# A change to a kernel

A Trainium2 kernel in raw Bass. Each change is traced through the code before it is run; then its result is given, and at the end why.

## The inputs

The reference program's inputs, by name, type and shape:

~~~text
x: float32 [8, 64, 512]
ctx_1024: float32 [8, 1601, 512]
mask_SxS2_ik0: int32 [64, 1601]
L0_xattn_Wq: float32 [512, 512]
L0_xattn_Wk: float32 [512, 512]
L0_xattn_Wv: float32 [512, 512]
L0_xattn_gru_wih: float32 [1536, 512]
L0_xattn_gru_whh: float32 [1536, 512]
L0_xattn_gru_bih: float32 [1536]
L0_xattn_gru_bhh: float32 [1536]
L0_xattn_slot_norm_w: float32 [512]
L0_xattn_input_norm_w: float32 [512]
L0_attn_ln_w: float32 [512]
L0_attn_ln_b: float32 [512]
L0_attn_A_log: float32 [512, 16]
L0_attn_B_mat: float32 [512, 16]
L0_attn_C_mat: float32 [512, 16]
L0_attn_D_vec: float32 [512]
L0_attn_out_w: float32 [512, 512]
L0_attn_out_b: float32 [512]
L0_attn_ln2_w: float32 [512]
L0_attn_ln2_b: float32 [512]
L0_attn_ffn1_w: float32 [2048, 512]
L0_attn_ffn1_b: float32 [2048]
L0_attn_ffn2_w: float32 [512, 2048]
L0_attn_ffn2_b: float32 [512]
L0_ffn_conv_w: float32 [512, 512, 3]
L0_ffn_conv_b: float32 [512]
L0_ffn_wqkv: float32 [1536, 512]
L0_ffn_bqkv: float32 [1536]
L0_ffn_wo: float32 [512, 512]
L0_ffn_bo: float32 [512]
L0_ffn_ln1_g: float32 [512]
L0_ffn_ln1_b: float32 [512]
L0_ffn_gate_w: float32 [512, 8]
L0_ffn_gate_b: float32 [8]
L0_ffn_w1: float32 [8, 512, 2048]
L0_ffn_b1: float32 [8, 2048]
L0_ffn_w2: float32 [8, 2048, 512]
L0_ffn_b2: float32 [8, 512]
L0_ffn_ln2_g: float32 [512]
L0_ffn_ln2_b: float32 [512]
L1_xattn_Wq: float32 [512, 512]
L1_xattn_bq: float32 [512]
L1_xattn_Wk: float32 [512, 512]
L1_xattn_bk: float32 [512]
L1_xattn_Wv: float32 [512, 512]
L1_xattn_bv: float32 [512]
L1_xattn_Wo: float32 [512, 512]
L1_xattn_bo: float32 [512]
L1_attn_Wq: float32 [512, 512]
L1_attn_bq: float32 [512]
L1_attn_Wk: float32 [512, 512]
L1_attn_bk: float32 [512]
L1_attn_Wv: float32 [512, 512]
L1_attn_bv: float32 [512]
L1_attn_Wo: float32 [512, 512]
L1_attn_bo: float32 [512]
L1_ffn_router_w: float32 [512, 8]
L1_ffn_w1: float32 [8, 512, 2048]
L1_ffn_w2: float32 [8, 2048, 512]
~~~

## The kernel

This version passes the check below. Parts that the changes do not touch are left out, as marked.

~~~python
import numpy as np
import concourse.bass as bass
from concourse import mybir
from contextlib import ExitStack, contextmanager
FP32, BF16, I32 = mybir.dt.float32, mybir.dt.bfloat16, mybir.dt.int32
FP32R = mybir.dt.float32r
ALU, ACT, AX = mybir.AluOpType, mybir.ActivationFunctionType, mybir.AxisListType
B, S, D = 8, 64, 512
T = B * S
P = 128
KC = D // P
M = 1601
MT = -(-M // P)
MP = MT * P
MLAST = M - (MT - 1) * P
HALF = [(0, 6), (6, MT - 6)]
H, HD = 16, 32
# ... lines 18 to 20 left out
CAP = T // E_
N_STATE = 16
RING = 4
MB = MP // 4
NEG = -1e30
AHEAD = 100
S1_TILES = ["wq", "wk", "wv"] + [f"{w}{g}" for g in (0, 2, 1) for w in ("whh", "wih")]
SMALL = [f"s1.{n}" for n in S1_TILES]
SMALL += ["s2.out"] + [f"s2.{w}{j}" for j in range(FS) for w in ("ffn1_", "ffn2_")]
SMALL += [f"s3.conv{k}" for k in range(3)] + ["s3.wq", "s3.wk", "s3.wv", "s3.wo"]
SMALL += ["s4.wq", "s4.wk", "s4.wv", "s4.wo", "s5.wq", "s5.wk", "s5.wv", "s5.wo"]
AT = {n: i for i, n in enumerate(SMALL)}
# ... lines 33 to 39 stand in the diff
    _n += _w
NVEC = _n
ROWS = [("gate_b", 8), ("bv3", D), ("bv4", D), ("bv5", D), ("iota_slot", D), ("iota_e", 4 * E_), ("in_last", 1)]
RAT, _n = {}, 0
for _k, _w in ROWS:
    RAT[_k] = _n
    _n += _w
NROW = _n
# ... lines 48 to 50 left out
        self.at, self.per = {}, {}
# ... lines 52 to 60 left out
    def step(self, name=None, by=1):
        return self.load(self.own_key, name, by)
    def same(self, name, other=None):
        self.new.at[name] = self.new.at[other] if other else (self.own_key, self.count[self.own_key], self.inside)
    def done(self, name, back=0):
        key, n, loop = self.marks.at.get(name, (self.own_key, 1, None))
        per, reps = self.marks.per.get((loop, key), (0, 1))
        if loop is None:
            return self.sems[key], n
        if loop == self.inside:
            assert n - per * back >= 0, (name, n, per)
            return self.sems[key], n - per * back + self.i * per
        return self.sems[key], n + per * (reps - 1)
# ... lines 74 to 81 left out
        self.new.at[name] = (key, self.count[key], loop)
    def own(self):
        n = self.count.get(self.own_key, 0)
        if self.inside is not None:
            n = n + self.i * self.marks.per.get((self.inside, self.own_key), (0, 1))[0]
        return self.sems[self.own_key], n
    @contextmanager
    def loop(self, eng, name, reps):
        before = dict(self.count)
# ... lines 91 to 104 left out
def build(nc, marks, new, t, stages=(1, 2, 3, 4, 5, 6)):
    ctx = ExitStack()
    with ctx:
        address = {}
        def sb(name, shape, dt=FP32):
            address[name] = nc.sbuf_base
            return ctx.enter_context(nc.sbuf_tensor(name, shape, dt))
        def part(name, of, k=0, n=D):
            return nc.alloc_sbuf_tensor_at(name, [P, KC, n], FP32R, offset=address[of] + round(4 * k * KC * D))
        X = sb("X", [P, KC, T])
        TS = [sb(f"T{k}", [P, KC, T]) for k in range(6)]
        ring = [sb(f"ring{s}", [P, KC, D]) for s in range(RING)]
        RA, RB, RC = (sb(n, [P, MT * D]) for n in ("RA", "RB", "RC"))
        n0 = HALF[0][1]
# ... lines 119 to 129 left out
        rows = sb("rows", [P, NROW])
# ... lines 131 to 135 left out
        rstd = sb("rstd", [P, T])
# ... lines 137 to 141 left out
        maskneg = sb("maskneg", [P, MP], BF16)
# ... lines 143 to 148 left out
        CL = [part("C_low0", "RA", 0, n0 * P), part("C_low1", "RA", n0 * P / D, HALF[1][1] * P)]
        CH = [part("C_high0", "T4", 0, n0 * P), part("C_high1", "T0", 0, HALF[1][1] * P)]
# ... lines 151 to 160 left out
        PS = ctx.enter_context(nc.psum_tensor("PS", [P, 8, 512], FP32))
        def v(name, c=0):
            k = VAT[name] + c
            return vec[:, k:k + 1]
# ... lines 165 to 167 left out
        block = ctx.enter_context(nc.Block())
        def bank(k, n=512):
            return PS[:, k, 0:n]
# ... lines 171 to 189 left out
        slot, before, place = {}, {}, 0
        last = [None] * RING
        for name, tile in order:
            if tile is None:
                place = -(-place // RING) * RING
# ... lines 195 to 230 left out
        def linear_pe(pe, at, tag, terms, banks, outs, after=(), chunks=None):
# ... lines 232 to 275 left out
        def by_group(a):
# ... lines 277 to 283 left out
        def norm_mean(pe, at, tag, x, after, k0=0):
# ... lines 285 to 294 left out
        def norm_scale(pe, at, tag, k0=0):
# ... lines 296 to 301 left out
        def norm_root(act, at, tag, eps):
            act.wait_ge(*at.done(f"{tag}.var"))
            act.activation(RSTD, PS[:, 6, P:2 * P], ACT.Sqrt, bias=v(eps)).then_inc(*at.step(f"{tag}.root"))
        def norm_act(act, at, tag, eps, xc):
            act.activation(unread[:, :], C["ident"][:, 0:1], ACT.Sqrt).then_inc(*at.step())
            for c in range(KC):
                act.wait_ge(*at.done(f"{tag}.centred.{c}"))
                act.activation(TS[5][:, c, :], xc[:, c, :], ACT.Square).then_inc(*at.step(f"{tag}.square.{c}"))
            norm_root(act, at, tag, eps)
        def norm_centre(dve, at, tag, x, xc, k0=0):
# ... lines 312 to 314 left out
            for c in range(KC):
                dve.tensor_tensor(by_group(xc[:, c, :]), by_group(x[:, c, :]), spread(k0), ALU.subtract).then_inc(*at.step(f"{tag}.centred.{c}"))
# ... lines 317 to 319 left out
        def norm_apply(dve, at, tag, xc, y, w=None, b=None, k0=0):
            dve.wait_ge(*at.done(f"{tag}.scale"))
# ... lines 322 to 332 left out
        def norm_dve(dve, at, tag, x, y, w=None, b=None, xc=None, k0=0):
# ... lines 334 to 367 left out
        def s1_pool(pool, at):
# ... lines 369 to 392 left out
            pool.wait_ge(*at.done("s1.wk"))
# ... lines 394 to 399 left out
            for it in range(3):
                L, N = f"s1.{it}", f"s1.{it + 1}"
# ... lines 402 to 441 left out
        def s1_pe(pe, at):
# ... lines 443 to 458 left out
            def product(oc):
                if oc == 0:
                    pe.wait_ge(*at.done("s1.wq"))
                    pe.wait_ge(*at.done("s1.wk"))
# ... lines 463 to 478 left out
            for it in range(3):
# ... lines 480 to 496 left out
                def transposes(b, h):
# ... lines 498 to 507 left out
                    mm.then_inc(*at.step(f"{L}.T{h}.{b}"))
# ... lines 509 to 530 left out
                def turn(b):
# ... lines 532 to 554 left out
                def recurrent(k, between=None):
                    w, tag, banks, first, last = GRU[k]
                    xh, xl, ready = (SLH, SLL, "state") if w[:3] == "whh" else (SNH, SNL, "update")
                    pe.wait_ge(*at.done(f"{L}.{w}.low"))
                    for oc in range(KC):
# ... lines 560 to 565 left out
                        for c in range(KC):
                            if oc == 0 and tag == "r":
                                pe.wait_ge(*at.done(f"{L}.{ready}.low{c}"))
# ... lines 569 to 618 left out
        def s1_act(act, at):
            def product_out(oc):
                act.wait_ge(*at.done(f"s1.G.{oc}"))
                act.activation(wt("s1.0.G")[:, oc, :], bank(PBANK[oc]), ACT.Copy, scale=v("slot_w", oc)).then_inc(*at.step(f"s1.G.{oc}.out"))
            def merged_out(j, kcs):
                g = GATES[j]
                for kc in kcs:
# ... lines 626 to 630 left out
                    act.activation(SPARE[j][kc], bank(MBANK[j][kc]).rearrange("p (c k) -> p c k", c=KC), ACT.Copy,
                                   scale=v("in_w", kc)).then_inc(*at.step(f"s1.m{g}.{kc}.out"))
# ... lines 633 to 635 left out
            def q_out(L, oc):
                act.wait_ge(*at.done(f"{L}.q.{oc}"))
                act.activation(SN[:, oc, :], bank(oc), ACT.Copy, scale=inws[:, oc:oc + 1]).then_inc(*at.step(f"{L}.q.{oc}.out"))
            def squares(b, h):
# ... lines 640 to 643 left out
                for m in range(m0, m0 + mt):
                    act.activation(unused[m % 2], cn(0, m), ACT.Square, accum_out=ssq[:, 0, m:m + 1]).then_inc(*at.step(f"s1.0.ssq.{b}"))
# ... lines 646 to 659 left out
            for it in range(3):
# ... lines 661 to 672 left out
                act.activation(rstd[:, :], bank(6), ACT.Sqrt, bias=v("eps6")).then_inc(*at.step(f"{L}.rms.root"))
                for oc in (1, 2, 3):
                    q_out(L, oc)
                def scores_out(b, h):
                    m0, mt = HALF[h]
                    act.wait_ge(*at.done(f"{L}.S{h}.{b}"))
                    if b:
                        act.wait_ge(*at.done(f"{L}.T{h}.{b - 1}"))
                    if h == 0:
                        act.activation(ss[:, 0:n0 * P].rearrange("p (a m) -> p a m", a=2),
                                       PS[:, 0:2, 0:n0 * S], ACT.Copy).then_inc(*at.step(f"{L}.S{h}.{b}.out"))
# ... lines 684 to 697 left out
                def high(k):
# ... lines 699 to 702 left out
                    act.activation(GH[k % 2][:, :, :], wt(w)[:, :, :], ACT.Copy).then_inc(*at.step(w + ".high"))
# ... lines 704 to 786 left out
            dve.tensor_tensor(kconv[:, :, 0:1], kconv[:, :, 0:1], vec[:, VAT["D"]:VAT["D"] + 4].unsqueeze(2), ALU.add).then_inc(*at.step("s2.response"))
            dve.wait_ge(*at.own())
        def s1_dve(dve, at):
# ... lines 790 to 794 left out
            def squares(b, h):
# ... lines 796 to 799 left out
                for m in range(m0, m0 + mt):
                    dve.wait_ge(*at.own())
                    dve.scalar_tensor_tensor(out=unused[2], in0=cn(1, m), scalar=1.0, in1=cn(1, m), op0=ALU.mult, op1=ALU.mult,
                                             accum_out=ssq[:, 1, m:m + 1]).then_inc(*at.step())
# ... lines 804 to 817 left out
            for it in range(3):
# ... lines 819 to 883 left out
                def low(k):
                    w = f"{L}.{GRU[k][0]}"
                    dve.wait_ge(*at.done(w + ".high"))
                    dve.tensor_tensor(ring_part[slot[w]][:, :, :], wt(w)[:, :, :], GH[k % 2][:, :, :].bitcast(FP32),
                                      ALU.subtract).then_inc(*at.step(w + ".low"))
# ... lines 889 to 897 left out
                for b in range(PAIRS):
# ... lines 899 to 911 left out
                    if b == PAIRS - 2:
                        if it == 0:
                            dve.wait_ge(*at.done(f"s1.m{GATES[1]}.stored"))
                        for c in range(KC):
                            dve.wait_ge(*at.done(f"{L}.state.high{c}"))
                            dve.tensor_tensor(SLL[:, c, :], SL[:, c, :], SLH[:, c, :].bitcast(FP32), ALU.subtract).then_inc(*at.step(f"{L}.state.low{c}"))
# ... lines 918 to 929 left out
                for c in range(KC):
                    dve.wait_ge(*at.done(f"{L}.update.high{c}"))
                    dve.tensor_tensor(SNL[:, c, :], UP[:, c, :], SNH[:, c, :].bitcast(FP32), ALU.subtract).then_inc(*at.step(f"{L}.update.low{c}"))
# ... lines 933 to 965 left out
        def expert_pe(pe, at, tag, w, ahead=None, between=None, turned={}):
            def hidden(s, k):
                pe.wait_ge(*at.done(w(k) + ".low"))
                for oc in range(KC):
# ... lines 970 to 973 left out
                    if (s, oc) in turned:
                        pe.wait_ge(*at.done(turned[s, oc]))
# ... lines 976 to 979 left out
            def output(s, k):
                pe.wait_ge(*at.done(w(k) + ".low"))
                for oc in range(KC):
                    if s == 0 and bank_reader.get(4 + oc):
                        pe.wait_ge(*at.done(bank_reader[4 + oc]))
                    for c in range(KC):
                        if oc == 0:
                            pe.wait_ge(*at.done(f"{tag}.h{s}.{c}.low"))
# ... lines 988 to 1002 left out
        def expert_high(act, at, w, k, ahead=None):
# ... lines 1004 to 1008 left out
            act.activation(high_at(k)[:, :, :], wt(w(k))[:, :, :], ACT.Copy).then_inc(*at.step(w(k) + ".high"))
        def expert_low(eng, at, w, k):
            eng.wait_ge(*at.done(w(k) + ".high"))
            eng.tensor_tensor(ring_part[slot[w(k)]][:, :, :], wt(w(k))[:, :, :], high_at(k)[:, :, :].bitcast(FP32),
                              ALU.subtract).then_inc(*at.step(w(k) + ".low"))
        def expert_act(act, at, tag, w, func, bias, raw, made, ahead=None, w_ahead=None, between=None):
            for k, x in enumerate(EXPERT):
# ... lines 1016 to 1028 left out
                for oc in range(KC):
                    act.wait_ge(*at.done(f"{tag}.h{s}.{oc}"))
                    if s:
                        act.wait_ge(*at.done(f"{tag}.h{s - 1}.{oc}.low"))
                    elif ahead:
                        act.wait_ge(*at.done(f"{ahead}.h3.{oc}.low"))
                    act.activation(raw[:, oc, :], bank(oc), func, bias=bias(4 * s + oc)).then_inc(*at.step())
                    act.activation(HH[s % 2][:, oc, :], bank(oc), func, bias=bias(4 * s + oc)).then_inc(*at.step(f"{tag}.h{s}.{oc}.out"))
                if between and k in between:
                    between[k]()
        def expert_dve(dve, at, tag, w, raw, made, between=None):
            for k, x in enumerate(EXPERT):
                if k + 1 < len(EXPERT) and k + 1 >= made:
                    expert_low(dve, at, w, k + 1)
                if x[0] == "a":
                    s = int(x[1])
                    for oc in range(KC):
                        dve.wait_ge(*at.done(f"{tag}.h{s}.{oc}.out"))
                        dve.tensor_tensor(HL[s % 2][:, oc, :], raw[:, oc, :], HH[s % 2][:, oc, :].bitcast(FP32),
                                          ALU.subtract).then_inc(*at.step(f"{tag}.h{s}.{oc}.low"))
                if between and k in between:
                    between[k]()
        def split_act(act, at, tag, x, ready, b):
            for c in range(KC):
                act.wait_ge(*at.done(f"{ready}.{c}"))
                act.activation(XH[:, c, :], x[:, c, :], ACT.Identity, bias=v(b, c)).then_inc(*at.step(f"{tag}.high{c}"))
        def split_dve(dve, at, tag, x, b):
            for c in range(KC):
                dve.wait_ge(*at.done(f"{tag}.high{c}"))
# ... lines 1058 to 1097 left out
        def s2_act(act, at):
# ... lines 1099 to 1102 left out
            act.activation(RSTD2, RSTD2, ACT.Sqrt, bias=v("eps5")).then_inc(*at.step("s2.ln1.root"))
            diagonals_act(act, at, range(EARLY, len(lag_groups)))
            for c in CONV_PE:
                act.wait_ge(*at.done(f"s2.lags.{c}.{S // LAGS - 1}"))
                n = pe_from[c] * S
                act.activation(Y2[:, c, n:T], bank(c)[:, n:T], ACT.Silu).then_inc(*at.step())
# ... lines 1109 to 1181 left out
        def values_of(pe, at, tag, V, bp):
            for g in range(KC):
# ... lines 1184 to 1190 left out
                mm.then_inc(*at.step(f"{tag}.T{bp}.{g}"))
# ... lines 1192 to 1194 left out
            for g in range(KC):
                pe.wait_ge(*at.done(f"{tag}.T{bp}.{g}.out"))
# ... lines 1197 to 1202 left out
        def attn_act(act, at, tag):
            def exps(bp):
                act.wait_ge(*at.done(f"{tag}.sub{bp}"))
                act.activation(raw5[bp % 2], raw5[bp % 2], ACT.Exp, scale=HD ** -0.5).then_inc(*at.step(f"{tag}.exp{bp}"))
            exps(0)
            exps(1)
            for bp in range(NBP):
                for g in range(KC):
                    act.wait_ge(*at.done(f"{tag}.T{bp}.{g}"))
                    if bp:
                        act.wait_ge(*at.done(f"{tag}.O{bp - 1}"))
                    act.activation(PT[:, g, :], bank(4 + g % 3), ACT.Copy).then_inc(*at.step(f"{tag}.T{bp}.{g}.out"))
                if bp + 2 < NBP:
                    exps(bp + 2)
        def attn_dve(dve, at, tag, O, mask, values):
            def maxima(bp):
                x, m = raw5[bp % 2], peak[bp % 2]
                ps = PS[:, 0:G, 0:KC * S].rearrange("p a (g k) -> p a g k", k=S)
                dve.wait_ge(*at.done(f"{tag}.S{bp}"))
                if bp >= 2:
                    dve.wait_ge(*at.done(f"{tag}.p{bp - 2}"))
                if mask:
                    dve.tensor_tensor(x.rearrange("p (a g) k -> p a (g k)", a=G), PS[:, 0:G, 0:KC * S],
                                      causal.rearrange("p g k -> p (g k)").unsqueeze(1).broadcast_to([P, G, KC * S]), ALU.add).then_inc(*at.step(f"{tag}.raw{bp}"))
                    dve.wait_ge(*at.own())
                    dve.tensor_reduce(m, x, AX.X, ALU.max).then_inc(*at.step())
                    dve.wait_ge(*at.own())
                    dve.tensor_tensor(x, x, m.unsqueeze(2).broadcast_to([P, H, S]), ALU.subtract).then_inc(*at.step(f"{tag}.sub{bp}"))
                    return
                dve.tensor_reduce(m.rearrange("p (a g) -> p a g", a=G), ps, AX.X, ALU.max).then_inc(*at.step())
                dve.wait_ge(*at.own())
                dve.tensor_tensor(x.rearrange("p (a g) k -> p a g k", a=G), ps,
                                  m.rearrange("p (a g) -> p a g", a=G).unsqueeze(3).broadcast_to([P, G, KC, S]), ALU.subtract).then_inc(*at.step(f"{tag}.sub{bp}"))
                at.same(f"{tag}.raw{bp}", f"{tag}.sub{bp}")
            def normalise(bp):
# ... lines 1238 to 1243 left out
                if bp >= 2:
                    dve.wait_ge(*at.done(f"{tag}.T{bp - 2}.3"))
# ... lines 1246 to 1264 left out
        def values_pe(pe, at, tag, w, x, banks, tts=range(T // P)):
# ... lines 1266 to 1277 left out
        def values_dve(dve, at, tag, V, bias, banks, tts=range(T // P)):
            for tt in tts:
                dve.wait_ge(*at.done(f"{tag}.{tt}"))
                dve.tensor_tensor(V[:, tt, :], bank(banks[tt % len(banks)]), row(bias, D), ALU.add).then_inc(*at.step(f"{tag}.{tt}.out"))
# ... lines 1282 to 1316 left out
        def gate_dve(dve, at, tag, bias, k):
            bc = lambda a: a.unsqueeze(2).broadcast_to([P, 4, E_])
            dve.wait_ge(*at.done(f"{tag}.logits"))
            dve.tensor_tensor(ga, gate_logits(k), row(bias, E_).unsqueeze(1).broadcast_to([P, 4, E_]), ALU.add).then_inc(*at.step(f"{tag}.logits.out"))
# ... lines 1321 to 1330 left out
        def high_part(act, at, w, high):
            act.wait_ge(*at.done(w))
            act.activation(high[:, :, :], wt(w)[:, :, :], ACT.Copy).then_inc(*at.step(w + ".high"))
        def low_part(eng, at, w, high):
            eng.wait_ge(*at.done(w + ".high"))
            eng.tensor_tensor(ring_part[slot[w]][:, :, :], wt(w)[:, :, :], high[:, :, :].bitcast(FP32), ALU.subtract).then_inc(*at.step(w + ".low"))
        def inner(xp, c):
            return xp[:, c, :, 1:S + 1]
        def linear3_pe(pe, at, tag, w, banks):
            pe.wait_ge(*at.done(w + ".low"))
            for oc in range(KC):
                if bank_reader.get(banks[oc]):
                    pe.wait_ge(*at.done(bank_reader[banks[oc]]))
                for c in range(KC):
                    if oc == 0:
                        pe.wait_ge(*at.done(f"s3.x3.low{c}"))
# ... lines 1347 to 1350 left out
        def s3_pool(pool, at):
# ... lines 1352 to 1366 left out
            pool.dma_start(PB, gates_out.unsqueeze(0).broadcast_to([P, E_, T])).then_inc(*at.load("gates_spread", "s3.pb"))
            for i in range(1, E_):
                expert_low(pool, at, MOE(i), 0)
        def s3_pe(pe, at):
# ... lines 1371 to 1384 left out
            pe.wait_ge(*at.done("s3.conv0.low"))
            for c in range(KC):
                pe.wait_ge(*at.done(f"s3.xp.low{c}"))
# ... lines 1388 to 1390 left out
            for k in (1, 2):
                pe.wait_ge(*at.done(f"s3.conv{k}.low"))
# ... lines 1393 to 1426 left out
        def s3_act(act, at):
# ... lines 1428 to 1430 left out
            for c in range(KC):
                act.wait_ge(*at.done(f"s3.ln.done.{c}"))
                act.activation(inner(XPH, c), TS[0][:, c, :].rearrange("p (b s) -> p b s", b=B), ACT.Copy).then_inc(*at.step(f"s3.xp.high{c}"))
            high_part(act, at, "s3.wq", W3H["s3.wq"])
            high_part(act, at, "s3.wk", W3H["s3.wk"])
            for c in range(KC):
                act.wait_ge(*at.done(f"s3.cv.{c}"))
                act.activation(X3[:, c, :], bank(c), ACT.Identity, bias=v("conv_b", c)).then_inc(*at.step())
                act.activation(X3H[:, c, :], bank(c), ACT.Identity, bias=v("conv_b", c)).then_inc(*at.step(f"s3.cv.{c}.out"))
# ... lines 1440 to 1454 left out
        def s3_dve(dve, at):
            def padded_low(c):
                dve.wait_ge(*at.done(f"s3.xp.high{c}"))
                dve.tensor_tensor(inner(XPL, c), TS[0][:, c, :].rearrange("p (b s) -> p b s", b=B), inner(XPH, c).bitcast(FP32),
                                  ALU.subtract).then_inc(*at.step(f"s3.xp.low{c}"))
            norm_centre(dve, at, "s3.ln", X, TS[0])
            norm_inverse(dve, at, "s3.ln")
            dve.wait_ge(*at.done("s3.ln.scale"))
            for c in range(KC):
                dve.tensor_tensor(by_group(TS[0][:, c, :]), by_group(TS[0][:, c, :]), spread(4), ALU.mult).then_inc(*at.step(f"s3.ln.done.{c}"))
# ... lines 1465 to 1468 left out
            for c in range(KC):
                dve.wait_ge(*at.done(f"s3.cv.{c}.out"))
                dve.tensor_tensor(X3L[:, c, :], X3[:, c, :], X3H[:, c, :].bitcast(FP32), ALU.subtract).then_inc(*at.step(f"s3.x3.low{c}"))
# ... lines 1472 to 1484 left out
            for i in range(E_):
# ... lines 1486 to 1489 left out
                for c in range(KC):
                    dve.wait_ge(*at.done(f"{L}.y{c}"))
                    to = tmp if i else acc
# ... lines 1493 to 1505 left out
            for c in range(KC):
                dve.tensor_tensor(X[:, c, :], X[:, c, :], acc[:, c, :], ALU.add).then_inc(*at.step(f"x3.{c}"))
            at.same("x3")
        KT = RC[:, 0:KC * MP].rearrange("p (g m) -> p g m", g=KC)
# ... lines 1510 to 1515 stand in the diff
        turned = [PTs[:, 0:4, :], PTs[:, 4:8, :],
                  TS[5][:, 2, :].rearrange("p (m q) -> p m q", q=P), TS[5][:, 3, :].rearrange("p (m q) -> p m q", q=P)]
        least4 = [[misc[:, 4 + 4 * a + 2 * q:6 + 4 * a + 2 * q] for q in (0, 1)] for a in (0, 1)]
        total4 = [[misc[:, 12 + 2 * a + q:13 + 2 * a + q] for q in (0, 1)] for a in (0, 1)]
        TG = [(k, min(4, MT - k)) for k in range(0, MT, 4)]
        NG = len(TG)
        BLOCKS = KC * NG * 2
        TBANK = [4, 5, 7]
        BY_DVE = [5, 7]
        SCALE = HD ** -0.5
# ... lines 1526 to 1533 stand in the diff
            pool.memset(KT[:, :, n0 * P + M1:MP], 0.0).then_inc(*at.step("s4.pad"))
            for b in range(B):
                N, L = f"s4.{b}", f"s4.{b - 1}"
                m0, mt = HALF[0]
# ... lines 1538 to 1543 left out
                pool.tensor_copy(CH[0][:, :, :], CT[0][:, :, :]).then_inc(*at.step(f"{N}.high0"))
                pool.wait_ge(*at.own())
                pool.tensor_tensor(CL[0][:, :, :], CT[0][:, :, :], CH[0][:, :, :].bitcast(FP32), ALU.subtract).then_inc(*at.step(f"{N}.low0"))
                m0, mt = HALF[1]
                if b:
                    pool.wait_ge(*at.done(f"{L}.t{BLOCKS - 1}"))
                pool.dma_start(CT[1][:, :, :], t["ctxT"][b, :, :, m0 * P:(m0 + mt) * P]).then_inc(*at.load("ctxT_loaded01", f"{N}.ct1"))
        def s4_pe(pe, at):
            norm_pe(pe, at, "s4.ln", X, chunk_steps("x3.") if 3 in stages else ["x"])
            linear_pe(pe, at, "s4.q", [("s4.wq", N4)], (0, 1, 2, 3), range(KC), chunks="s4.ln.done")
# ... lines 1554 to 1561 stand in the diff
                        n = 2 * oc + j
                        m = slice(*KCOLS[h][j])
                        w = m.stop - m.start
                        if n >= 4:
                            pe.wait_ge(*at.done(f"{N}.K{h}.{n - 4}.out"))
                        elif h:
                            pe.wait_ge(*at.done(f"{N}.K0.{n + 4}.out"))
# ... lines 1569 to 1578 stand in the diff
                m0, mt = HALF[h]
                for j in js:
                    if j >= 2:
                        pe.wait_ge(*at.done(f"{N}.V{h}.{j - 2}.out"))
                    elif h:
                        pe.wait_ge(*at.done(f"{N}.V0.{HALF[0][1] - 2 + j}.out"))
                    elif b:
                        pe.wait_ge(*at.done(f"s4.{b - 1}.t{BLOCKS - 2 + j}.out"))
                    for c in range(KC):
                        k, m = 4 + (m0 + j) % 2, slice(j * P, (j + 1) * P)
                        pe.matmul(bank(k), CH[h][:, c, m], wvh[:, c, :], start=(c == 0), stop=False)
                        pe.matmul(bank(k), CH[h][:, c, m], wvl[:, c, :], start=False, stop=False)
                        mm = pe.matmul(bank(k), CL[h][:, c, m], wvh[:, c, :], start=False, stop=(c == KC - 1))
                    mm.then_inc(*at.step(f"{N}.V{h}.{j}"))
                if js[-1] == mt - 1:
                    at.same(f"{N}.V{h}", f"{N}.V{h}.{mt - 1}")
            def scores(b, g, h):
                N = f"s4.{b}"
                if g == 0 and h == 0:
# ... lines 1598 to 1613 stand in the diff
                s = (g * NG + k) * 2 + q
                if s == 2:
                    if b:
                        pe.wait_ge(*at.done(f"s4.{b - 1}.t{BLOCKS - 3}.out"))
                else:
                    free = f"{N}.t{s - 3}.out" if s >= 3 else f"{N}.V1.{HALF[1][1] - 1}.out"
                    for due in at.last(free, *([f"{N}.p{g}.{q}"] if k == 0 else [])):
                        pe.wait_ge(*due)
                for j in range(n):
                    mm = pe.transpose(PS[:, TBANK[s % 3], j * P:(j + 1) * P], prob[2 * (g % 2) + q][:, (m0 + j) * P:(m0 + j + 1) * P], C["ident"])
                mm.then_inc(*at.step(f"{N}.t{s}"))
            def values(b, g, k):
                N = f"s4.{b}"
                m0, n = TG[k]
                s = (g * NG + k) * 2
                if k == 0 and (g or b):
                    pe.wait_ge(*at.done(f"{N}.o{g - 1}.out" if g else f"s4.{b - 1}.o{KC - 1}.out"))
                for due in at.last(f"{N}.t{s}.out", f"{N}.t{s + 1}.out"):
# ... lines 1632 to 1640 stand in the diff
                vals(b, 0, range(HALF[0][1]))
                keys(b, 1)
                vals(b, 1, range(0, 1))
                scores(b, 0, 0)
                vals(b, 1, range(1, 4))
                scores(b, 0, 1)
                vals(b, 1, range(4, HALF[1][1]))
# ... lines 1648 to 1667 left out
            N = f"s4.{B - 1}"
# ... lines 1669 to 1674 left out
        def turn_wait(eng, at, b, s):
            eng.wait_ge(*at.done(f"s4.{b}.t{s}"))
            n = TG[s % (2 * NG) // 2][1]
            return turned[s % 4][:, 0:n, :], PS[:, TBANK[s % 3], 0:n * P].rearrange("p (m q) -> p m q", q=P)
        def s4_act(act, at):
            norm_act(act, at, "s4.ln", "eps5", TS[0])
            act.wait_ge(*at.done("s4.wk"))
            if before_wk_high:
                act.wait_ge(*at.done(before_wk_high + ".used"))
            act.activation(W4["wk"][0][:, :, :], wt("s4.wk")[:, :, :], ACT.Copy).then_inc(*at.step("s4.wk.high"))
            linear_out(act, at, "s4.q", (0, 1, 2, 3), range(KC), lambda ps, c: act.activation(Q4[:, c, :], ps, ACT.Identity, bias=v("bq4", c)))
            act.wait_ge(*at.done("s4.wv"))
            act.activation(W4["wv"][0][:, :, :], wt("s4.wv")[:, :, :], ACT.Copy).then_inc(*at.step("s4.wv.high"))
            act.wait_ge(*at.done("s4.flag"))
            def keys_out(b, h):
                N = f"s4.{b}"
                m0, mt = HALF[h]
                for n in range(8):
# ... lines 1693 to 1699 stand in the diff
            def exps(b, g, q):
                N = f"s4.{b}"
                x = prob[2 * (g % 2) + q]
                act.wait_ge(*at.done(f"{N}.m{g}.1.{q}"))
                act.activation(x, x, ACT.Exp, bias=least4[g % 2][q][:, 1:2], scale=-1.0,
                               accum_out=total4[g % 2][q]).then_inc(*at.step(f"{N}.exp{g}.{q}"))
            def turn_out(b, s):
                to, of = turn_wait(act, at, b, s)
                act.activation(to, of, ACT.Copy).then_inc(*at.step(f"s4.{b}.t{s}.out"))
# ... lines 1709 to 1719 left out
        def s4_dve(dve, at):
# ... lines 1721 to 1724 left out
            dve.wait_ge(*at.own())
            dve.tensor_scalar(maskneg[:, :], keep, -NEG, NEG, ALU.mult, ALU.add).then_inc(*at.step())
            dve.tensor_reduce(flag, keep, AX.X, ALU.max).then_inc(*at.step("s4.flag"))
            norm_dve(dve, at, "s4.ln", X, N4, xc=N4)
# ... lines 1729 to 1746 stand in the diff
                dve.reciprocal(sm, sm).then_inc(*at.step())
                dve.wait_ge(*at.own())
                dve.tensor_scalar(x, x, sm, flag, ALU.mult, ALU.mult).then_inc(*at.step(f"s4.{b}.p{g}.{q}"))
            def values_in(b, h, js):
                N = f"s4.{b}"
                m0, mt = HALF[h]
                for j in js:
                    dve.wait_ge(*at.done(f"{N}.V{h}.{j}"))
                    dve.tensor_tensor(VT[:, m0 + j, :], bank(4 + (m0 + j) % 2), row("bv4", D), ALU.add).then_inc(*at.step(f"{N}.V{h}.{j}.out"))
                    if h == 0 and j < KC:
                        dve.wait_ge(*at.done(f"{N}.high1.{j}"))
                        dve.tensor_tensor(CL[1][:, j, :], CT[1][:, j, :], CH[1][:, j, :].bitcast(FP32), ALU.subtract).then_inc(*at.step(f"{N}.low1"))
            def turn_out(b, s):
                to, of = turn_wait(dve, at, b, s)
                dve.tensor_copy(to, of).then_inc(*at.step(f"s4.{b}.t{s}.out"))
            def out(b, g):
                N = f"s4.{b}"
# ... lines 1764 to 1795 stand in the diff
                    turn_out(b, g * 2 * NG + BY_DVE[1])
                    if g + 1 < KC:
                        normalise(b, g + 1, 1)
                out(b, KC - 1)
            for c in range(KC):
                dve.wait_ge(*at.done(f"s4.wo_.{c}"))
                dve.scalar_tensor_tensor(out=X[:, c, :], in0=bank(c), scalar=v("bo4", c), in1=X[:, c, :],
                                             op0=ALU.add, op1=ALU.add).then_inc(*at.step(f"s4.wo_.{c}.out"))
            at.same("x4", "s4.wo_.3.out")
        N5, Q5, K5, V5, O5 = TS[0], TS[1], TS[2], TS[3], TS[4]
        trig = RC[:, 4200:4200 + 2 * T].rearrange("p (a s) -> p a s", a=2)
        def rotate_pe(pe, at, tag, x, of, cs, k0):
            for c in cs:
                pe.wait_ge(*at.done(f"{of}.{c}.out"))
# ... lines 1810 to 1859 left out
                dve.scalar_tensor_tensor(out=X[:, c, :], in0=bank(c), scalar=v("bo5", c), in1=X[:, c, :],
                                             op0=ALU.add, op1=ALU.add).then_inc(*at.step(f"s5.o.{c}.out"))
# ... lines 1862 to 1877 left out
        def s6_pe(pe, at):
# ... lines 1879 to 1908 left out
            turn = [0]
# ... lines 1910 to 2069 left out
        def _(sync):
# ... lines 2071 to 2073 left out
            for name, tile in order:
# ... lines 2075 to 2086 left out
                    source = t["tiles"][tile] if isinstance(tile, int) else scratch[("s1.G", "s1.m0", "s1.m1", "s1.m2").index(tile)]
# ... lines 2088 to 2098 left out
                else:
                    for n, (j, x, k) in enumerate(ORDER6):
                        if n < AHEAD6:
                            sync.wait_ge(*at.done(home6[n][2]))
                        else:
                            jj, xx, kk = ORDER6[n - AHEAD6]
                            sync.wait_ge(*at.done(f"s6.w{jj}.{xx}.{kk}.used"))
# ... lines 2106 to 2121 left out
        def _(act):
            at = Steps(sems, "scalar_done", marks, new)
            act.wait_ge(*at.done("x"))
            act.activation(rstd[:, 2 * P:2 * P + 1], C["ident"][:, 0:1], ACT.Copy).then_inc(*at.step(by=AHEAD))
# ... lines 2126 to 2145 left out
def _tiles(w, n=None):
    a, b = w.shape[0] // D, w.shape[1] // D
    return w.reshape(a, KC, P, b, D).transpose(0, 3, 2, 1, 4).reshape(a * b, P, KC, D)
def layout(i):
    f = lambda n: np.asarray(i[n])
    feat = lambda a: a.reshape(T, D).T.reshape(KC, P, T).transpose(1, 0, 2)
    ctx = np.zeros((B, MP, D), np.float32)
    ctx[:, :M] = f("ctx_1024")
    g, a0, f0 = "L0_xattn_", "L0_attn_", "L0_ffn_"
    tiles = [f(g + "Wq"), f(g + "Wk"), f(g + "Wv")]
    for k in (0, 2, 1):
        tiles += [f(g + "gru_whh")[k * D:(k + 1) * D].T, f(g + "gru_wih")[k * D:(k + 1) * D].T]
    tiles += [f(a0 + "out_w").T]
    for j in range(FS):
# ... lines 2160 to 2166 stand in the diff
               ln_b=a0 + "ln_b", D=a0 + "D_vec", out_b=a0 + "out_b", ln2_w=a0 + "ln2_w", ln2_b=a0 + "ln2_b",
               ffn1_b=a0 + "ffn1_b", ffn2_b=a0 + "ffn2_b", conv_b=f0 + "conv_b", bqkv=f0 + "bqkv", bo3=f0 + "bo",
# ... lines 2169 to 2174 stand in the diff
                           rep(np.arange(D, dtype=np.float32)), rep(np.tile(np.arange(E_, dtype=np.float32), 4)),
                           (np.arange(P)[:, None] < MLAST).astype(np.float32)], axis=1)
    gates = np.stack([f(f0 + "gate_w").reshape(KC, P, E_), f("L1_ffn_router_w").reshape(KC, P, E_)]).transpose(2, 0, 1, 3)
    gates = np.pad(gates.reshape(P, -1), ((0, 0), (0, HD - E_)))
    abc = np.stack([f(a0 + n).reshape(KC, P, N_STATE) for n in ("A_log", "B_mat", "C_mat")]).transpose(2, 0, 1, 3).reshape(P, 3, -1)
    r = np.arange(P)
    rot = np.zeros((P, P), np.float32)
    rot[r[1::2], r[::2]] = -1
    rot[r[::2], r[1::2]] = 1
    squares = np.stack([np.eye(P), np.full((P, P), 1 / D), np.ones((P, P)), np.where(r[None] % S <= r[:, None] % S, 0, NEG), np.where(r[None] % S <= r[:, None] % S, 0, NEG),
                        r[:, None] < r[None], rot]).astype(np.float32)
    ang = np.outer(np.arange(S, dtype=np.float32), (1.0 / np.float32(10000.0) ** (np.arange(0, HD, 2, dtype=np.float32) / HD)))
    ang = np.tile(ang[:, (r % HD) // 2].T, (1, B)).astype(np.float32)
    mask = np.zeros((P, MP), np.int32)
# ... lines 2189 to 2192 left out
        "tiles": np.stack([_tiles(w)[0] for w in tiles]),
# ... lines 2194 to 2214 left out
~~~

## The check

Each version is built for the chip and then run in the instruction-level simulator with its race detector on. The run must end, and the outputs must be finite and agree with the reference within bounds. A version can fail by a data race, a semaphore race, a deadlock, NaN or inf, wrong values, a read of memory that it has not written, or a refusal by the build. The simulator fills memory that was never written with NaN and refuses most reads of bytes that still belong to an earlier tile.

## Change 1, to the kernel above

~~~diff
--- before.py
+++ after.py
@@ -33,7 +33,7 @@
 VECS = [("slot_w", 4), ("in_w", 4), ("bih", 12), ("bhh", 12), ("ln_w", 4), ("ln_b", 4), ("D", 4), ("out_b", 4),
         ("ln2_w", 4), ("ln2_b", 4), ("ffn1_b", 16), ("ffn2_b", 4), ("conv_b", 4), ("bqkv", 12), ("bo3", 4),
         ("ln1_g", 4), ("ln1_b", 4), ("ln2_g", 4), ("ln2b3", 4), ("b1", 16 * E_), ("b2", 4 * E_),
-        ("bq4", 4), ("bk4", 4), ("bo4", 4), ("bq5", 4), ("bk5", 4), ("bo5", 4), ("eps5", 1), ("eps6", 1)]
+        ("bq4", 4), ("bk4", 4), ("bk4s", 4), ("bo4", 4), ("bq5", 4), ("bk5", 4), ("bo5", 4), ("eps5", 1), ("eps6", 1)]
 VAT, _n = {}, 0
 for _k, _w in VECS:
     VAT[_k] = _n
@@ -1510,6 +1510,7 @@
         VT = RB[:, 0:MT * D].rearrange("p (m d) -> p m d", d=D)
         N4, Q4, O4 = TS[0], TS[2], TS[3]
         QS = TS[1][:, 3, 0:KC * S].rearrange("p (g q) -> p g q", g=KC)
+        QSB = TS[1][:, 3, KC * S:2 * KC * S].rearrange("p (g q) -> p g q", g=KC)
         keep, flag = PTs[:, :, :].rearrange("p m k -> p (m k)"), misc[:, 0:1]
         ra_pr = RA[:, KC * n0 * P:KC * n0 * P + 2 * MP].rearrange("p (a m) -> p a m", a=2)
         prob = [PR[:, 0, :], PR[:, 1, :], ra_pr[:, 0, :], ra_pr[:, 1, :]]
@@ -1526,8 +1527,15 @@
         W4 = {}
         if 4 in stages:
             W4 = {"wk": (ring_part[slot["s4.wo"]], ring_part[slot["s4.wk"]]), "wv": (ring_part[slot["s4.wq"]], ring_part[slot["s4.wv"]])}
+        WRAP = [nc.alloc_sbuf_tensor_at("wrapped_high", [P, KC, P], FP32R, offset=-(-address["rows"] // 32) * 32 + 4 * RAT["bv3"]),
+                nc.alloc_sbuf_tensor_at("wrapped_low", [P, KC, P], FP32R, offset=-(-address["rstd"] // 32) * 32)]
         M1 = (M - HALF[1][0] * P + 1) // 2 * 2
         KCOLS = [[(0, n0 * S), (n0 * S, n0 * P)], [(0, HALF[1][1] * S), (HALF[1][1] * S, M1)]]
+        def head4(g, p, u):
+            return 8 * (g // 2) + 4 * u + 2 * (g % 2) + p
+        def scored(r):
+            w0, w1 = n0 * S, HALF[1][1] * S
+            return [(r * w0, w0), (n0 * P + r * w1, w1)]
         def s4_pool(pool, at):
             if 3 in stages:
                 pool.wait_ge(*at.done("s3.x5"))
@@ -1554,8 +1562,14 @@
             for due in at.last("s4.wk.low", "s4.wv.low", *(f"s4.q.{c}.out" for c in range(KC))):
                 pe.wait_ge(*due)
             (wkh, wkl), (wvh, wvl) = W4["wk"], W4["wv"]
+            def key_columns(w, wrapped, c, oc, h):
+                if h and oc == KC - 1:
+                    return wrapped[:, c, :]
+                return w[:, c, oc * P + h * S:(oc + 1) * P + h * S]
             def keys(b, h):
                 N = f"s4.{b}"
+                if b == 0 and h:
+                    pe.wait_ge(*at.done("s4.wrapped"))
                 pe.wait_ge(*at.done(f"{N}.low{h}"))
                 for oc in range(KC):
                     for j in (0, 1):
@@ -1569,10 +1583,10 @@
                         elif b:
                             pe.wait_ge(*at.done(f"s4.{b - 1}.m{KC - 1}.1.{n // 2}"))
                         for c in range(KC):
-                            f = slice(oc * P, (oc + 1) * P)
-                            pe.matmul(bank(n % 4, w), wkh[:, c, f], CH[h][:, c, m], start=(c == 0), stop=False)
-                            pe.matmul(bank(n % 4, w), wkh[:, c, f], CL[h][:, c, m], start=False, stop=False)
-                            mm = pe.matmul(bank(n % 4, w), wkl[:, c, f], CH[h][:, c, m], start=False, stop=(c == KC - 1))
+                            high, low = key_columns(wkh, WRAP[0], c, oc, h), key_columns(wkl, WRAP[1], c, oc, h)
+                            pe.matmul(bank(n % 4, w), high, CH[h][:, c, m], start=(c == 0), stop=False)
+                            pe.matmul(bank(n % 4, w), high, CL[h][:, c, m], start=False, stop=False)
+                            mm = pe.matmul(bank(n % 4, w), low, CH[h][:, c, m], start=False, stop=(c == KC - 1))
                         mm.then_inc(*at.step(f"{N}.K{h}.{n}"))
             def vals(b, h, js):
                 N = f"s4.{b}"
@@ -1598,16 +1612,17 @@
                     pe.wait_ge(*at.done(f"{N}.qs"))
                     pe.wait_ge(*at.done("s4.pad"))
                     pe.wait_ge(*at.done(f"{N}.K1.7.out"))
-                for turn, heads in enumerate(((0, 1, 2, 3), (1, 0, 3, 2))):
-                    for a in heads:
-                        q, jj = a // 2, (a % 2) ^ turn
-                        if not turn and a % 2 == 0 and (g or h):
-                            pe.wait_ge(*at.done(f"{N}.m{g}.0.{q}" if h else f"{N}.m{g - 1}.1.{q}"))
-                        r, j = slice(a * HD, (a + 1) * HD), 2 * h + jj
-                        mm = pe.matmul(PS[(a % 2) * S:(a % 2 + 1) * S, 2 * q + jj, 0:MB], QS[r, g, :], KT[r, g, j * MB:(j + 1) * MB],
-                                       start=True, stop=True)
-                        if turn and a % 2 == 0:
-                            mm.then_inc(*at.step(f"{N}.S{g}.{h}.{q}"))
+                for p in (0, 1):
+                    if g or h:
+                        pe.wait_ge(*at.done(f"{N}.m{g}.0.{p}" if h else f"{N}.m{g - 1}.1.{p}"))
+                    for late, (m, w) in enumerate(scored(h)):
+                        for u in (0, 1):
+                            block = 4 * (g // 2) + 2 * u + g % 2
+                            place = (block - late) % 8
+                            r = slice(place % 2 * S + p * HD, place % 2 * S + (p + 1) * HD)
+                            mm = pe.matmul(PS[u * S:(u + 1) * S, 2 * p + late, 0:w], (QSB if late else QS)[r, place // 2, :], KT[r, place // 2, m:m + w],
+                                           start=True, stop=True)
+                    mm.then_inc(*at.step(f"{N}.S{g}.{h}.{p}"))
             def transposes(b, g, k, q):
                 N = f"s4.{b}"
                 m0, n = TG[k]
@@ -1632,9 +1647,11 @@
                     pe.wait_ge(*due)
                 for j in range(n):
                     for q in (0, 1):
-                        f = (2 * g + q) * S
-                        mm = pe.matmul(PS[q * S:(q + 1) * S, 6, 0:P], VT[:, m0 + j, f:f + S], turned[(s + q) % 4][:, j, :],
-                                       start=(m0 + j == 0), stop=(m0 + j == MT - 1))
+                        f = [slice(head4(g, q, u) * HD, (head4(g, q, u) + 1) * HD) for u in (0, 1)]
+                        for u in (0, 1):
+                            a = 2 * q + u
+                            mm = pe.matmul(PS[a * HD:(a + 1) * HD, 6, 0:P], VT[:, m0 + j, f[u]], turned[(s + q) % 4][:, j, :],
+                                           start=(m0 + j == 0), stop=(m0 + j == MT - 1))
                 mm.then_inc(*at.step(f"{N}.v{g}.{k}"))
             keys(0, 0)
             for b in range(B):
@@ -1693,7 +1710,7 @@
                     c0, c1 = KCOLS[h][n % 2]
                     act.wait_ge(*at.done(f"{N}.K{h}.{n}"))
                     act.activation(KT[:, n // 2, m0 * P + c0:m0 * P + c1], bank(n % 4, c1 - c0),
-                                       ACT.Identity, bias=v("bk4", n // 2)).then_inc(*at.step(f"{N}.K{h}.{n}.out"))
+                                       ACT.Identity, bias=v("bk4s" if h else "bk4", n // 2)).then_inc(*at.step(f"{N}.K{h}.{n}.out"))
                     if h == 0 and n >= KC:
                         act.wait_ge(*at.done(f"{N}.ct1"))
                         act.activation(CH[1][:, n - KC, :], CT[1][:, n - KC, :], ACT.Copy).then_inc(*at.step(f"{N}.high1.{n - KC}"))
@@ -1729,18 +1746,23 @@
             for w in ("wk", "wv"):
                 dve.wait_ge(*at.done(f"s4.{w}.high"))
                 dve.tensor_tensor(W4[w][1][:, :, :], wt(f"s4.{w}")[:, :, :], W4[w][0][:, :, :].bitcast(FP32), ALU.subtract).then_inc(*at.step(f"s4.{w}.low"))
+            dve.wait_ge(*at.own())
+            for to, of in zip(WRAP, W4["wk"]):
+                dve.tensor_copy(to[:, :, 0:S], of[:, :, D - S:D].bitcast(FP32)).then_inc(*at.step())
+                dve.tensor_copy(to[:, :, S:P], of[:, :, 0:S].bitcast(FP32)).then_inc(*at.step("s4.wrapped"))
             for c in range(KC):
                 dve.wait_ge(*at.done(f"s4.q.{c}.out"))
-            def maxima(b, g, h, q):
+            def maxima(b, g, h):
                 N, a = f"s4.{b}", g % 2
-                dve.wait_ge(*at.done(f"{N}.S{g}.{h}.{q}"))
-                if h:
-                    dve.wait_ge(*at.done(f"{N}.m{g}.0.{q}"))
-                cols = slice(2 * h * MB, 2 * (h + 1) * MB)
-                dve.tensor_tensor_reduce(out=prob[2 * a + q][:, cols].rearrange("p (j m) -> p j m", m=MB),
-                                         in0=PS[:, 2 * q:2 * q + 2, 0:MB], in1=maskneg[:, cols].rearrange("p (j m) -> p j m", m=MB),
-                                         scale=-SCALE, scalar=least4[a][q][:, 0:1] if h else 3e38, op0=ALU.add, op1=ALU.min,
-                                         accum_out=least4[a][q][:, h:h + 1]).then_inc(*at.step(f"{N}.m{g}.{h}.{q}"))
+                for late, (m, w) in enumerate(scored(h)):
+                    for p in (0, 1):
+                        low = least4[a][p]
+                        dve.wait_ge(*at.done(f"{N}.S{g}.{h}.{p}"))
+                        if h or late:
+                            dve.wait_ge(*at.done(f"{N}.least{g}.{h}.{p}" if late else f"{N}.m{g}.0.{p}"))
+                        dve.tensor_tensor_reduce(out=prob[2 * a + p][:, m:m + w], in0=PS[:, 2 * p + late, 0:w], in1=maskneg[:, m:m + w],
+                                                 scale=-SCALE, scalar=low[:, 1 - late:2 - late] if h or late else 3e38, op0=ALU.add, op1=ALU.min,
+                                                 accum_out=low[:, late:late + 1]).then_inc(*at.step(f"{N}.m{g}.{h}.{p}" if late else f"{N}.least{g}.{h}.{p}"))
             def normalise(b, g, q):
                 x, sm = prob[2 * (g % 2) + q], total4[g % 2][q]
                 dve.wait_ge(*at.done(f"s4.{b}.exp{g}.{q}"))
@@ -1764,32 +1786,32 @@
                 dve.wait_ge(*at.done(f"{N}.v{g}.{NG - 1}"))
                 for q in (0, 1):
                     for r in (0, 1):
-                        k = q * S + r * HD
+                        k = (2 * q + r) * HD
                         dve.tensor_copy(O4[k:k + HD, g, b * S:(b + 1) * S], PS[k:k + HD, 6, r * S:(r + 1) * S]).then_inc(*at.step(f"{N}.o{g}.out"))
             for b in range(B):
                 if b:
                     dve.wait_ge(*at.done(f"s4.{b - 1}.S3.1.1"))
-                dve.tensor_copy(QS, Q4[:, :, b * S:(b + 1) * S]).then_inc(*at.step(f"s4.{b}.qs"))
+                q4 = Q4[:, :, b * S:(b + 1) * S]
+                dve.tensor_copy(QS, q4).then_inc(*at.step())
+                dve.tensor_copy(QSB[0:S, :, :], q4[S:P, :, :]).then_inc(*at.step())
+                dve.tensor_copy(QSB[S:P, 0:KC - 1, :], q4[0:S, 1:KC, :]).then_inc(*at.step())
+                dve.tensor_copy(QSB[S:P, KC - 1, :], q4[0:S, 0, :]).then_inc(*at.step(f"s4.{b}.qs"))
                 values_in(b, 0, range(HALF[0][1]))
                 values_in(b, 1, range(0, 1))
-                maxima(b, 0, 0, 0)
-                maxima(b, 0, 0, 1)
+                maxima(b, 0, 0)
                 values_in(b, 1, range(1, 4))
-                maxima(b, 0, 1, 0)
-                maxima(b, 0, 1, 1)
+                maxima(b, 0, 1)
                 values_in(b, 1, range(4, 6))
                 normalise(b, 0, 0)
                 normalise(b, 0, 1)
                 values_in(b, 1, range(6, HALF[1][1]))
                 for g in range(KC):
                     if g + 1 < KC:
-                        maxima(b, g + 1, 0, 0)
-                        maxima(b, g + 1, 0, 1)
+                        maxima(b, g + 1, 0)
                     if g:
                         out(b, g - 1)
                     if g + 1 < KC:
-                        maxima(b, g + 1, 1, 0)
-                        maxima(b, g + 1, 1, 1)
+                        maxima(b, g + 1, 1)
                     turn_out(b, g * 2 * NG + BY_DVE[0])
                     if g + 1 < KC:
                         normalise(b, g + 1, 0)
@@ -2160,7 +2182,8 @@
         tiles += [f(a0 + "ffn1_w")[j * D:(j + 1) * D].T, f(a0 + "ffn2_w")[:, j * D:(j + 1) * D].T]
     tiles += [f(f0 + "conv_w")[:, :, k].T for k in range(3)]
     tiles += [f(f0 + "wqkv")[k * D:(k + 1) * D].T for k in range(3)] + [f(f0 + "wo").T]
-    tiles += [f("L1_xattn_" + n) for n in ("Wq", "Wk", "Wv", "Wo")] + [f("L1_attn_" + n).T for n in ("Wq", "Wk", "Wv", "Wo")]
+    by_group = f("L1_xattn_Wo").reshape(2, 2, 2, 2, HD, D).transpose(0, 2, 3, 1, 4, 5).reshape(D, D)
+    tiles += [f("L1_xattn_" + n) for n in ("Wq", "Wk", "Wv")] + [by_group] + [f("L1_attn_" + n).T for n in ("Wq", "Wk", "Wv", "Wo")]
     experts = lambda w1, w2: np.stack([np.concatenate([(_tiles(w1[x]) if ab == "a" else _tiles(w2[x]))[int(s):int(s) + 1]
                                        for ab, s in ("a0", "a1", "b0", "a2", "b1", "a3", "b2", "b3")]) for x in range(E_)])
     src = dict(slot_w=g + "slot_norm_w", in_w=g + "input_norm_w", bih=g + "gru_bih", bhh=g + "gru_bhh", ln_w=a0 + "ln_w",
@@ -2169,6 +2192,7 @@
                ln1_g=f0 + "ln1_g", ln1_b=f0 + "ln1_b", ln2_g=f0 + "ln2_g", ln2b3=f0 + "ln2_b", b1=f0 + "b1", b2=f0 + "b2",
                bq4="L1_xattn_bq", bk4="L1_xattn_bk", bo4="L1_xattn_bo", bq5="L1_attn_bq", bk5="L1_attn_bk", bo5="L1_attn_bo")
     eps = {"eps5": np.full((P, 1), 1e-5, np.float32), "eps6": np.full((P, 1), 1e-6, np.float32)}
+    eps["bk4s"] = np.roll(f("L1_xattn_bk"), -S).reshape(-1, P).T
     vecs = np.concatenate([eps[n] if n in eps else f(src[n]).reshape(-1, P).T for n, _ in VECS], axis=1)
     rep = lambda a: np.broadcast_to(a, (P, a.shape[-1]))
     rows = np.concatenate([rep(f(f0 + "gate_b")), rep(f(f0 + "bqkv")[2 * D:]), rep(f("L1_xattn_bv")), rep(f("L1_attn_bv")),
~~~

### Trace

1. Hunks in order.
 - `VECS` gains `bk4s`, 4 columns.
 - `QSB` is the other half of `TS[1][:, 3]`.
 - `WRAP` lays two [P, 4, 128] FP32R tensors over `rows` (from `bv3`) and `rstd`. `head4` and `scored` are new.
 - `keys` for h=1 uses weight columns shifted by 64 and waits `s4.wrapped`.
 - `scores` is re-indexed over p, late, u in banks 0-3.
 - `values` writes four 32-row blocks of bank 6.
 - `keys_out` picks `bk4s` for h=1.
 - DVE fills `WRAP`. `maxima` handles both p and gains `least` steps. `out` writes its partition start as `(2 * q + r) * HD`. `QSB` gets three copies.
 - Host: Wo rows are permuted and `bk4s` is built.

2. Shapes. MT=13, `HALF`=[(0,6),(6,7)], n0=6, MP=1664. `M1`=(1601-768+1)//2*2=834, so the key pieces are 384+384 and 448+386. `scored(0)`=[(0,384),(768,448)] and `scored(1)`=[(384,384),(1216,448)]. They tile 0..1664 once. The widest output is 448 fp32, 1792 B, inside one bank. Columns 1602..1663 come from the pad memset, and `pe.wait_ge(*at.done("s4.pad"))` stands before their read.

3. Do h=1 keys and their bias agree? For oc=0..2 the columns are oc*128+64 to oc*128+192, ending at 448 for oc=2. For oc=3 `wrapped` holds columns 448..511 then 0..63, from `of[:, :, D - S:D]` and `of[:, :, 0:S]`. `np.roll(bk, -64)[i]` is bk[i+64], so it has the same order, wrap included.

4. Does `QSB` match? `QSB[0:S]` takes q4[64:128, c], `QSB[S:P, c]` takes q4[0:64, c+1], and the last takes chunk 0: feature i+64 mod 512. In `scores` the block is 4*(g//2)+2u+g%2 and place=(block-late)%8. At g=0, u=0, late=1: block 0 gives place 7, so chunk 3, rows 64+32p. That is QSB/late feature 448+32p, which is original 0+32p, head p. At g=3, u=1: block 7; late place 6, chunk 3, rows 32p, original 448+32p, head 14+p. `head4(3,p,1)`=8+4+2+p=14+p. They agree.

5. Do the partition moves in the `QSB` copies (64 to 0, 0 to 64) break a DVE rule? Each has one tensor input, 64 partitions, and a quadrant start. The Trainium skill's Vector page tracks the start quadrants of inputs and of the output separately, and its state page counts channels from each instruction's start partition. No two-SBUF-input hang pair arises from a copy. Nothing printed forbids it.

6. Row tiles per bank. The PSUM page warns that two TensorE writes from different row tiles may collide in one bank. In one (p, late) the two u blocks differ by 2, so `place % 2` is equal and both matmuls start at the same row. They write partitions 0-63 and 64-127 of bank 2p+late. The other late uses the other row tile but the other bank. On the next g the row tile flips, after `at.done(f"{N}.m{g}.0.{p}" if h else f"{N}.m{g - 1}.1.{p}")`. The hazard does not occur. Each matmul has start and stop, so no accumulation is lost.

7. Is a bank rewritten under a DVE read? `m{g}.h.p` is the late=1 reduce on bank 2p+1. The `least` reduce on bank 2p is earlier on DVE, whose queue is strict FIFO, and both raise the same counter. The m-wait therefore covers both. `keys` for the next batch waits `m3.1.{n//2}` with n%4 in banks 2*(n//2)+…, still the p pair. For g=0, h=0 the `K1.7.out` wait covers the keys' readers, and that matters because h=0 reads columns 768..1215.

8. Minimum chain. h=0 late 0: 3e38 into low[0]; late 1: low[0] into low[1]; h=1 late 0: low[1] into low[0]; late 1: low[0] into low[1]. `exps` takes `least4[..][:, 1:2]`, the full minimum. Each link waits: `least{g}.0.p`, `m{g}.0.p`, `least{g}.1.p`. The scalar and accumulator columns always differ. Reuse after two groups follows `normalise`, which waited that exp.

9. h=0 now also writes `prob` columns 768..1215, of which columns from 832 formerly belonged to h=1. Could transposes of g-1 still read them? DVE runs `turn_out(b, g * 2 * NG + BY_DVE[1])`, block 7 of 8, the last of the group, in the preceding trip. It waits that transpose before `maxima(b, g + 1, 0)`, and matmuls complete in program order. The overlap of `prob[2]` with `CL[1]` in RA is entered only at g=1, after all of `values_in(b, 1, …)`. Where PR lies is left out.

10. `QSB` bytes. `C_high1` starts at T0 and has 4*896=3584 floats, so it takes T1 elements 0..1535. `TS[1][:, 3]` is 1536..2047, and QS ends at 1791. `QSB` is 1792..2047, free of it. Rewriting waits `s4.{b-1}.S3.1.1`, still the last score matmul. PE waits `qs`, now the fourth copy. FIFO completion covers the earlier three.

11. `WRAP` bytes. `rows` offset 8 floats = 32 B and length 512 floats is exactly `bv3`; `bv4` starts at 520. `rstd` is [P, 512], exactly 512 floats. The rounding to 32 presumes the allocator places buffers that way, which is not printed. `bv3` is a stage 3 bias, and its named reader form `values_dve` is on DVE. `dve.wait_ge(*at.own())` precedes the copies, so those reads are over. RSTD of `s4.ln` is written by ACT and read by PE's scale. `norm_apply` waited `scale`, and `s4.wv.high` on ACT's counter is later than the root. The next RSTD write is `s5` after `.var`, which follows x4 and hence every keys use. Further uses of either buffer on left-out lines cannot be seen.

12. Are the copies ordered and legal? The low weights were written by DVE, and `at.own()` waits for them. The high ones were waited through `.high`. Outputs are FP32R, and the values are already in that form. PE waits `s4.wrapped`, whose mark is the last of four, before keys(0,1). DVE reaches it without needing keys, so no cycle forms. Local `block` and `place` in `scores` only shadow outer names.

13. Does moving `m` later lock PE and DVE? `maxima` h=0 late 0 needs S p=0 and p=1. PE issues both p without a wait on this h's `m`. Scores h=1 p=0 then waits `m{g}.0.0`, which DVE reaches from S alone. It progresses.

14. `values`, `out` and Wo. a=2q+u writes quadrant a, K=128, with start only at the first key tile. `first_mm` clears per quadrant, so the four groups stay apart. The useful columns are u*64.., and `out` copies k=(2q+r)*32 with `r * S`: matching. O4 order is g=(gh,gl), p, u, hd. Head 8gh+4u+2gl+p gives Wo axes (gh,u,gl,p), and transpose(0,2,3,1) gives gh,gl,p,u. It matches. Output partition 96 is a legal column tile.

15. Weighing. Indexing, bank reuse, the minimum chain and the permutation all close on printed lines. The riskiest new access is `WRAP` over `rows` and `rstd`, ordered by `dve.wait_ge(*at.own())` and `s4.wrapped`. What remains open is unseen readers of those bytes and the allocator's rounding. `vec` grows 16 B, too little for a sum. The forecast is that the version will pass.

Verdict before the run: it passes the check (chance of passing: 83 in 100).

### Result

The version passed the check. It also gave the right result on a Trainium2 chip.

## Why change 1 passed

A near version deadlocked:

~~~text
DeadlockException: Deadlock detected!
simulate(): machine quiescent with 54 timeline(s) still parked — deadlock:
  core 0 I-11697: parked on SemWait { wait: SyncWait { sync_type: semaphore, id: 102, ant_name: Some("vector_done"), wait_mode: sem_ge_imm, wait_value: Some(1166), wait_reg: None }, receive_overhead_ns: 29 }
  core 0 I-21395: parked on SemWait { wait: SyncWait { sync_type: semaphore, id: 102, ant_name: Some("vector_done"), wait_mode: sem_ge_imm, wait_value: Some(1164), wa
~~~

From that version to this one:

~~~diff
--- before.py
+++ after.py
@@ -1760,8 +1760,8 @@
                         dve.wait_ge(*at.done(f"{N}.S{g}.{h}.{p}"))
                         if h or late:
-                            dve.wait_ge(*at.done(f"{N}.m{g}.{h}.{p}" if late else f"{N}.m{g}.0.{p}"))
+                            dve.wait_ge(*at.done(f"{N}.least{g}.{h}.{p}" if late else f"{N}.m{g}.0.{p}"))
                         dve.tensor_tensor_reduce(out=prob[2 * a + p][:, m:m + w], in0=PS[:, 2 * p + late, 0:w], in1=maskneg[:, m:m + w],
                                                  scale=-SCALE, scalar=low[:, 1 - late:2 - late] if h or late else 3e38, op0=ALU.add, op1=ALU.min,
-                                                 accum_out=low[:, late:late + 1]).then_inc(*at.step(f"{N}.m{g}.{h}.{p}"))
+                                                 accum_out=low[:, late:late + 1]).then_inc(*at.step(f"{N}.m{g}.{h}.{p}" if late else f"{N}.least{g}.{h}.{p}"))
             def normalise(b, g, q):
                 x, sm = prob[2 * (g % 2) + q], total4[g % 2][q]
~~~

The place that could most easily break is the chain of minima inside `maxima`. Each `late` reduction reads the value that the `late`=0 reduction of the same p accumulated, so it waits for that step under a name. In the code, setting `self.new.at[name]` again overwrites, so a name used twice means its last increment.

The near version gave both reductions the name `m{g}.{h}.{p}`. Its `late` reduction waited on that name, hence on its own increment. The passing lines name the first `least{g}.{h}.{p}` and wait on that, leaving `m{g}.{h}.{p}` to the last reader.

The message fits, though it names no engine or line. If the four increments at g=0, h=0 of the first batch are 1162 to 1165, the third, `late`=1 at p=0, waits for 1164, its own. The next DVE step, `V1.1.out`, is 1166, and PE waits for it in `vals` at j=3 before `scores(0, 0, 1)`. So I-21395 is likely the DVE reduction and I-11697 a PE matmul.

The deciding rule comes from the code: a wait must not name its own instruction's increment. The same naming also lets `m{g}.{h}.{p}` cover both banks of p for PE.

The trace in hindsight. Steps 8 and 13 decided it: step 8 lists the waits `least{g}.0.p`, `m{g}.0.p` and `least{g}.1.p`, and step 13 follows PE and DVE through them. Neither states that a reused name means its last increment, which is the point the near version missed.

Recounted: `scored` tiles 0 to 1664, heads p and 14+p, `QSB` at 1792 to 2047, `wrapped` 512 floats in each place.

Step 11 rested on left-out lines: the allocator's rounding, other readers of `rows` and `rstd`, and the next RSTD write. Step 9 left the place of PR open. The passing run settles these for this build in the simulator, and the chip's result was right.

To carry over. When one step is split in two and the second waits for the first by its name, check that the two have different names where the builder keeps only a name's last increment, and that outside waiters hold the later one.
